# A change to a kernel

A Trainium2 kernel in Tile. Each change is traced through the code before it is run; then its result is given, and at the end why.

## The reference

~~~python
import numpy as np
import jax
import jax.numpy as jnp
def _softmax(x, axis=-1):
    return jax.nn.softmax(x, axis=axis)
def _gelu(x):
    return jax.nn.gelu(x, approximate=True)
def _silu(x):
    return jax.nn.silu(x)
def _sigmoid(x):
    return jax.nn.sigmoid(x)
def _layernorm(x, axis=-1, eps=1e-05):
    m = jnp.mean(x, axis=axis, keepdims=True)
    v = jnp.var(x, axis=axis, keepdims=True)
    return (x - m) / jnp.sqrt(v + eps)
def _scatter_add(tgt, idx, src, axis=0):
    return tgt.at[idx].add(src)
def _segment_sum(src, seg, n):
    return jax.ops.segment_sum(src, seg, n)
kernel_name = 'mk_seq_preln_d1_jaxref_r4_f75eec'
def setup_inputs(seed: int=0):
    np.random.seed(seed)
    _w = jnp.asarray
    def _L0_attn_setup():
        import jax, jax.numpy as jnp
        import numpy as np
        D_IN = 256
        D_OUT = 256
        key = jax.random.key(seed)
        kx, kq, kk, kv = jax.random.split(key, 4)
        x = jax.random.normal(kx, (4, 512, D_IN), dtype=jnp.float32)
        s = 1.0 / np.sqrt(D_IN)
        Wq = jax.random.uniform(kq, (D_IN, D_OUT), jnp.float32, -s, s)
        Wk = jax.random.uniform(kk, (D_IN, D_OUT), jnp.float32, -s, s)
        Wv = jax.random.uniform(kv, (D_IN, D_OUT), jnp.float32, -s, s)
        return {'x': x, 'Wq': Wq, 'Wk': Wk, 'Wv': Wv}
    _L0_attn_in = _L0_attn_setup()
    def _L0_ffn_setup():
        import jax, jax.numpy as jnp
        import numpy as np
        B, S, H = (2, 512, 256)
        E_ROUTED = 8
        TOP_K = 2
        I = 512
        key = jax.random.key(seed)
        ks = jax.random.split(key, 9)
        s = 0.02
        return {'x': jax.random.normal(ks[0], (B, S, H), dtype=jnp.float32), 'shared_gate': jax.random.normal(ks[1], (I, H), dtype=jnp.float32) * s, 'shared_up': jax.random.normal(ks[2], (I, H), dtype=jnp.float32) * s, 'shared_down': jax.random.normal(ks[3], (H, I), dtype=jnp.float32) * s, 'gate_w': jax.random.normal(ks[4], (E_ROUTED, H, I), dtype=jnp.float32) * s, 'up_w': jax.random.normal(ks[5], (E_ROUTED, H, I), dtype=jnp.float32) * s, 'down_w': jax.random.normal(ks[6], (E_ROUTED, I, H), dtype=jnp.float32) * s, 'router_w': jax.random.normal(ks[7], (E_ROUTED, H), dtype=jnp.float32) * s, 'routing_bias': jnp.zeros((E_ROUTED,), dtype=jnp.float32)}
    _L0_ffn_in = _L0_ffn_setup()
    _d = {'L0_attn_x': _L0_attn_in['x'], 'L0_attn_Wq': _L0_attn_in['Wq'], 'L0_attn_Wk': _L0_attn_in['Wk'], 'L0_attn_Wv': _L0_attn_in['Wv'], 'L0_ffn_shared_gate': _L0_ffn_in['shared_gate'], 'L0_ffn_shared_up': _L0_ffn_in['shared_up'], 'L0_ffn_shared_down': _L0_ffn_in['shared_down'], 'L0_ffn_gate_w': _L0_ffn_in['gate_w'], 'L0_ffn_up_w': _L0_ffn_in['up_w'], 'L0_ffn_down_w': _L0_ffn_in['down_w'], 'L0_ffn_router_w': _L0_ffn_in['router_w'], 'L0_ffn_routing_bias': _L0_ffn_in['routing_bias']}
    _x0 = _d['L0_attn_x']
    _d['L0_attn_x'] = jax.random.normal(jax.random.fold_in(jax.random.key(seed), 1), (8, 512, 256), dtype=_x0.dtype)
    del _x0
    return _d
def reference(L0_attn_x, L0_attn_Wq, L0_attn_Wk, L0_attn_Wv, L0_ffn_shared_gate, L0_ffn_shared_up, L0_ffn_shared_down, L0_ffn_gate_w, L0_ffn_up_w, L0_ffn_down_w, L0_ffn_router_w, L0_ffn_routing_bias):
    def _L0_attn_ref(x, Wq, Wk, Wv):
        import jax, jax.numpy as jnp
        import numpy as np
        D_IN = 256
        D_OUT = 256
        n = x.shape[1]
        q = jnp.einsum('bnd,de->bne', x, Wq)
        k = jnp.einsum('bnd,de->bne', x, Wk)
        v = jnp.einsum('bnd,de->bne', x, Wv)
        scores = jnp.einsum('bqe,bke->bqk', q, k)
        causal = jnp.tril(jnp.ones((n, n), dtype=bool))
        scores = jnp.where(causal, scores, -jnp.inf)
        attn = jax.nn.softmax(scores / jnp.sqrt(jnp.float32(k.shape[-1])), axis=-1)
        return jnp.einsum('bqk,bke->bqe', attn, v)
    def _L0_ffn_ref(x, shared_gate, shared_up, shared_down, gate_w, up_w, down_w, router_w, routing_bias):
        import jax, jax.numpy as jnp
        import numpy as np
        B, S, H = (2, 512, 256)
        E_ROUTED = 8
        TOP_K = 2
        I = 512
        b, s, h = x.shape
        shared = jnp.einsum('bsi,hi->bsh', jax.nn.silu(jnp.einsum('bsh,ih->bsi', x, shared_gate)) * jnp.einsum('bsh,ih->bsi', x, shared_up), shared_down)
        logits = jnp.einsum('bsh,eh->bse', x, router_w) + routing_bias
        probs = jax.nn.sigmoid(logits)
        scores, indices = jax.lax.top_k(probs, TOP_K)
        scores = scores / jnp.sum(scores, axis=-1, keepdims=True)
        t = b * s
        xf = x.reshape(t, h)
        idx = indices.reshape(t, TOP_K)
        sc = scores.reshape(t, TOP_K)
        w = jnp.zeros((t, E_ROUTED), dtype=x.dtype)
        w = w.at[jnp.arange(t)[:, None], idx].add(sc)
        g = jax.nn.silu(jnp.einsum('th,ehi->tei', xf, gate_w))
        u = jnp.einsum('th,ehi->tei', xf, up_w)
        combined = jnp.einsum('tei,eih,te->th', g * u, down_w, w)
        return shared + combined.reshape(b, s, h)
    x = L0_attn_x
    x = x + _L0_attn_ref(_layernorm(x, axis=-1), L0_attn_Wq, L0_attn_Wk, L0_attn_Wv)
    x = x + _L0_ffn_ref(_layernorm(x, axis=-1), L0_ffn_shared_gate, L0_ffn_shared_up, L0_ffn_shared_down, L0_ffn_gate_w, L0_ffn_up_w, L0_ffn_down_w, L0_ffn_router_w, L0_ffn_routing_bias)
    return x
_drawn_inputs = setup_inputs
def setup_inputs(seed=0):
    import zlib
    import numpy as np
    out = dict(_drawn_inputs(seed))
    spreads = {'L0_ffn_routing_bias': (0.0, 0.8)}
    factors = {'L0_ffn_gate_w': 3.398,
     'L0_ffn_up_w': 3.355,
     'L0_ffn_down_w': 3.355,
     'L0_ffn_router_w': 3.923,
     'L0_ffn_shared_gate': 2.858,
     'L0_ffn_shared_up': 2.692,
     'L0_ffn_shared_down': 2.703}
    for name, (base, spread) in spreads.items():
        noise = np.random.default_rng([zlib.crc32(name.encode()), seed]).standard_normal(out[name].shape)
        drawn = base * np.exp(spread * noise) if base else spread * noise
        out[name] = jnp.asarray(drawn.astype(out[name].dtype))
    for name, factor in factors.items():
        out[name] = (out[name] * factor).astype(out[name].dtype)
    return out
~~~

## The kernel

This version passes the check below. Lines that stand in the diff are not repeated here, as marked.

~~~python
from contextlib import ExitStack
import concourse.bass as bass
# ... lines 3 to 18 stand in the diff
    tc: tile.TileContext,
    x: bass.AP,
    wq: bass.AP,
    wk: bass.AP,
    wv: bass.AP,
    sh_gate: bass.AP,
    sh_up: bass.AP,
    sh_down: bass.AP,
    gate_w: bass.AP,
    up_w: bass.AP,
    down_w: bass.AP,
    router: bass.AP,
    r_bias: bass.AP,
    out: bass.AP,
):
# ... lines 34 to 60 stand in the diff
        nc.scalar.dma_start(out=t, in_=w.rearrange("(c p) e -> p c e", p=P))
        w_qkv.append(t)
    wq_sb, wk_sb, wv_sb = w_qkv
    r_sb = const.tile([P, ND, E], F32, tag="router", name="r_sb")
    nc.scalar.dma_start(out=r_sb, in_=router.rearrange("(c p) e -> p c e", p=P))
# ... lines 66 to 281 stand in the diff
    import concourse.tile as _tile
    from concourse import mybir as _mybir
    from concourse.bass_utils import run_bass_kernel_spmd as _run
    given = {k: _np.asarray(v) for k, v in inputs.items()}
    laid = {
        "x": given["L0_attn_x"],
        "wq": given["L0_attn_Wq"],
        "wk": given["L0_attn_Wk"],
        "wv": given["L0_attn_Wv"],
        "sh_gate": given["L0_ffn_shared_gate"].T,
        "sh_up": given["L0_ffn_shared_up"].T,
        "sh_down": given["L0_ffn_shared_down"].T,
        "gate_w": given["L0_ffn_gate_w"],
        "up_w": given["L0_ffn_up_w"],
        "down_w": given["L0_ffn_down_w"],
        "router": given["L0_ffn_router_w"].T,
        "r_bias": given["L0_ffn_routing_bias"].reshape(1, -1),
    }
    nc = _bacc.Bacc("TRN2", target_bir_lowering=False, num_devices=1)
    arrays, args = {}, []
    for name, a in laid.items():
        a = _np.ascontiguousarray(a)
        arrays[f"in_{name}_dram"] = a
        args.append(nc.dram_tensor(f"in_{name}_dram", a.shape, _mybir.dt.from_np(a.dtype), kind="ExternalInput").ap())
    out = nc.dram_tensor("out_0_dram", given["L0_attn_x"].shape, F32, kind="ExternalOutput").ap()
    with _tile.TileContext(nc) as tc:
        kernel_body(tc, *args, out)
    r = _run(nc, [arrays], core_ids=[0])
    return r.results[0]["out_0_dram"]
~~~

## The check

Each version is built for the chip and then run in the instruction-level simulator with its race detector on. The run must end, and the outputs must be finite and agree with the reference within bounds. A version can fail by a data race, a semaphore race, a deadlock, NaN or inf, wrong values, a read of memory that it has not written, or a refusal by the build. The simulator fills memory that was never written with NaN and refuses most reads of bytes that still belong to an earlier tile. Tile gives a tile its slot at its first write; tiles of one tag take their slots in the order in which the code first writes them, while other ready work may be reordered; a deadlock over slots is found when the kernel is built.

## Change 1, to the kernel above

~~~diff
--- before.py
+++ after.py
@@ -3,16 +3,19 @@
 import concourse.tile as tile
 from concourse import mybir
 from concourse.bass import ds, ts
-from concourse.masks import make_causal_mask, make_identity
+from concourse.masks import make_causal_mask, make_identity, make_upper_triangular
 from concourse._compat import with_exitstack
 F32 = mybir.dt.float32
+I32 = mybir.dt.int32
 AF = mybir.ActivationFunctionType
 ALU = mybir.AluOpType
 AX = mybir.AxisListType
 PSUM = bass.MemoryType.PSUM
+DRAM = bass.MemoryType.DRAM
 P = 128
 EPS = 1e-5
 MASKED = -1e30
+IN_TABLE = "the table's entries are worked out below from counts of tokens, and lie within these bounds for any counts"
 @with_exitstack
 def kernel_body(
     ctx: ExitStack,
@@ -34,27 +37,30 @@
     nc = tc.nc
     B, S, D = x.shape
     E, _, I = gate_w.shape
+    TOP = 2
     NT = S // P
     ND = D // P
     NI = I // P
     NALL = B * NT
+    T = B * S
+    NS = (TOP * T + E * (P - 1)) // P
+    ROWS = E * T + NS * P
+    WE = 2 * ND * I + NI * D
+    EARLY = B // 2
     RS = 1.0 / D ** 0.5
     assert D == 256, "the scale of the scores is a power of two, so it goes into q exactly"
     const = ctx.enter_context(tc.tile_pool(name="const", bufs=1))
     keep = ctx.enter_context(tc.tile_pool(name="keep", bufs=1))
-    weights = ctx.enter_context(tc.tile_pool(name="weights", bufs=3))
-    work = ctx.enter_context(tc.tile_pool(name="work", bufs=2))
     small = ctx.enter_context(tc.tile_pool(name="small", bufs=4))
+    dram = ctx.enter_context(tc.tile_pool(name="dram", bufs=1, space=DRAM))
     ps_t = ctx.enter_context(tc.tile_pool(name="ps_t", bufs=2, space=PSUM))
     ps_m = ctx.enter_context(tc.tile_pool(name="ps_m", bufs=4, space=PSUM))
     ps_o = ctx.enter_context(tc.tile_pool(name="ps_o", bufs=2, space=PSUM))
-    xs = [keep.tile([P, NT, D], F32, tag=f"x{b}", name=f"x{b}") for b in range(B)]
-    hTs = [keep.tile([P, ND, S], F32, tag=f"hT{b}", name=f"hT{b}") for b in range(B)]
-    def load_x(b):
-        src = x[b].rearrange("(c p) d -> p c d", p=P)
-        for c in range(NT):
-            nc.sync.dma_start(out=xs[b][:, c, :], in_=src[:, c, :])
-    load_x(0)
+    rows_h = dram.tile([ROWS, D], F32, tag="rows_h", name="rows_h")
+    rows_y = dram.tile([NS * P, D], F32, tag="rows_y", name="rows_y")
+    x2_d = [dram.tile([P, NT, D], F32, tag=f"x2d{b}", name=f"x2d{b}") for b in range(B)]
+    sh_d = [dram.tile([P, NT, D], F32, tag=f"shd{b}", name=f"shd{b}") for b in range(EARLY)]
+    hT_d = {b: dram.tile([P, ND, S], F32, tag=f"hTd{b}", name=f"hTd{b}") for b in range(EARLY, B)}
     w_qkv = []
     for n, w in (("q", wq), ("k", wk), ("v", wv)):
         t = const.tile([P, ND, D], F32, tag=f"w{n}", name=f"w{n}")
@@ -66,216 +72,404 @@
     bias_sb = const.tile([P, NT, E], F32, tag="bias", name="bias_sb")
     for c in range(NT):
         nc.scalar.dma_start(out=bias_sb[:, c, :], in_=r_bias.to_broadcast([P, E]))
-    for b in range(1, B):
-        load_x(b)
     ident = const.tile([P, P], F32, tag="ident", name="ident")
     make_identity(nc, ident)
     causal = const.tile([P, P], F32, tag="causal", name="causal")
     make_causal_mask(nc, causal, MASKED)
     minus_half = const.tile([P, NT], F32, tag="mhalf", name="minus_half")
     nc.gpsimd.memset(minus_half, -0.5)
-    order = const.tile([P, NALL, E], F32, tag="order", name="order")
+    before = const.tile([P, P], F32, tag="before", name="before")
+    make_upper_triangular(nc, before, 1.0, diag=False)
+    ones = const.tile([P, P], F32, tag="ones", name="ones")
+    nc.gpsimd.memset(ones, 1.0)
+    order = const.tile([P, NT, E], F32, tag="order", name="order")
+    base = const.tile([P, NT, E], F32, tag="base", name="base")
     for e in range(E):
         nc.gpsimd.memset(order[:, :, e : e + 1], float(E - e))
-    logits = keep.tile([P, NALL, E], F32, tag="logits", name="logits")
-    w_ffn = {}
-    def load_ffn(e):
-        g, u, d = (sh_gate, sh_up, sh_down) if e == 0 else (gate_w[e - 1], up_w[e - 1], down_w[e - 1])
-        wg = weights.tile([P, ND, I], F32, tag="wg", name=f"wg{e}")
-        wu = weights.tile([P, ND, I], F32, tag="wu", name=f"wu{e}")
-        wd = weights.tile([P, NI, D], F32, tag="wd", name=f"wd{e}")
-        nc.sync.dma_start(out=wg, in_=g.rearrange("(c p) i -> p c i", p=P))
-        nc.sync.dma_start(out=wu, in_=u.rearrange("(c p) i -> p c i", p=P))
-        nc.sync.dma_start(out=wd, in_=d.rearrange("(c p) h -> p c h", p=P))
-        w_ffn[e] = (wg, wu, wd)
-    def stats_of(mv, b, c):
+        nc.gpsimd.memset(base[:, :, e : e + 1], float(e * T))
+    steps = const.tile([P, E, NALL], F32, tag="steps", name="steps")
+    nc.gpsimd.iota(steps, pattern=[[0, E], [P, NALL]], base=0, channel_multiplier=0,
+                   allow_small_or_imprecise_dtypes=True)
+    slot_no = const.tile([P, NS, E], F32, tag="slot_no", name="slot_no")
+    nc.gpsimd.iota(slot_no, pattern=[[1, NS], [0, E]], base=0, channel_multiplier=0,
+                   allow_small_or_imprecise_dtypes=True)
+    w_all = keep.tile([P, E * WE], F32, tag="w_all", name="w_all")
+    w_sh = keep.tile([P, WE], F32, tag="w_sh", name="w_sh")
+    def load_expert(dst, g, u, d):
+        gu = ND * I
+        nc.sync.dma_start(out=dst[:, :gu].rearrange("p (c i) -> p c i", c=ND), in_=g.rearrange("(c p) i -> p c i", p=P))
+        nc.sync.dma_start(out=dst[:, gu : 2 * gu].rearrange("p (c i) -> p c i", c=ND), in_=u.rearrange("(c p) i -> p c i", p=P))
+        nc.sync.dma_start(out=dst[:, 2 * gu :].rearrange("p (c h) -> p c h", c=NI), in_=d.rearrange("(c p) h -> p c h", p=P))
+    run = keep.tile([P, NT + 1, E], F32, tag="run", name="run")
+    nc.gpsimd.memset(run, 0.0)
+    hots = [keep.tile([P, NALL, E], F32, tag=f"hot{r}", name=f"hot{r}") for r in range(TOP)]
+    tops = [keep.tile([P, NALL], F32, tag=f"top{r}", name=f"top{r}") for r in range(TOP)]
+    slots = [keep.tile([P, NALL], F32, tag=f"slot{r}", name=f"slot{r}") for r in range(TOP)]
+    def stats_of(mv, src, c):
         st = small.tile([P, 6], F32, tag="bnst", name="bnst")
-        nc.vector.bn_stats(out=st, in_=xs[b][:, c, :])
+        nc.vector.bn_stats(out=st, in_=src)
         nc.vector.bn_aggr(out=mv[:, c, :], in_=st)
-    def normalized_T(mv, b, dst):
+    def rstd_of(mv):
         var = small.tile([P, NT], F32, tag="var", name="var")
         nc.vector.tensor_scalar_add(var, mv[:, :, 1], EPS)
         rstd = small.tile([P, NT], F32, tag="rstd", name="rstd")
         nc.gpsimd.tensor_tensor(out=rstd, in0=var, in1=minus_half, op=ALU.pow)
-        xn = work.tile([P, NT, D], F32, tag="xn", name="xn")
-        for c in range(NT):
-            nc.vector.tensor_scalar(
-                out=xn[:, c, :], in0=xs[b][:, c, :],
-                scalar1=mv[:, c, 0:1], scalar2=rstd[:, c : c + 1],
-                op0=ALU.subtract, op1=ALU.mult,
-            )
-        for k in range(ND):
-            pt = ps_t.tile([P, S], F32, tag="t", name="pt")
-            for c in range(NT):
-                nc.tensor.transpose(pt[:, ts(c, P)], xn[:, c, ts(k, P)], ident)
-            nc.scalar.copy(dst[:, k, :], pt)
-    def project(b):
-        mv = small.tile([P, NT, 2], F32, tag="mv", name="mv")
-        for c in range(NT):
-            stats_of(mv, b, c)
-        xT = work.tile([P, ND, S], F32, tag="xT", name="xT")
-        normalized_T(mv, b, xT)
-        qT = work.tile([P, ND, S], F32, tag="qT", name="qT")
-        kT = work.tile([P, ND, S], F32, tag="kT", name="kT")
-        v = work.tile([P, NT, D], F32, tag="v", name="v")
-        for w, dst in ((wq_sb, qT), (wk_sb, kT)):
-            for m in range(ND):
-                pm = ps_m.tile([P, S], F32, tag="m", name="pm")
+        return rstd
+    with ExitStack() as first:
+        work = first.enter_context(tc.tile_pool(name="work", bufs=2))
+        def load_x(b):
+            t = work.tile([P, NT, D], F32, tag="x", name=f"x{b}", bufs=2)
+            src = x[b].rearrange("(c p) d -> p c d", p=P)
+            for c in range(NT):
+                nc.sync.dma_start(out=t[:, c, :], in_=src[:, c, :])
+            return t
+        def normalized_T(mv, xb, dst, tag, bufs):
+            rstd = rstd_of(mv)
+            rows = []
+            for c in range(NT):
+                xn = work.tile([P, D], F32, tag=tag, name=tag, bufs=bufs)
+                nc.vector.tensor_scalar(
+                    out=xn, in0=xb[:, c, :],
+                    scalar1=mv[:, c, 0:1], scalar2=rstd[:, c : c + 1],
+                    op0=ALU.subtract, op1=ALU.mult,
+                )
+                rows.append(xn)
+            for k in range(ND):
+                pt = ps_t.tile([P, S], F32, tag="t", name="pt")
+                for c in range(NT):
+                    nc.tensor.transpose(pt[:, ts(c, P)], rows[c][:, ts(k, P)], ident)
+                nc.scalar.copy(dst[:, k, :], pt)
+            return rows
+        def project(xb):
+            mv = small.tile([P, NT, 2], F32, tag="mv", name="mv")
+            for c in range(NT):
+                stats_of(mv, xb[:, c, :], c)
+            xT = work.tile([P, ND, S], F32, tag="xT", name="xT", bufs=1)
+            normalized_T(mv, xb, xT, "xn", 4)
+            qT = work.tile([P, ND, S], F32, tag="qT", name="qT")
+            kT = work.tile([P, ND, S], F32, tag="kT", name="kT")
+            v = work.tile([P, NT, D], F32, tag="v", name="v")
+            for w, dst in ((wq_sb, qT), (wk_sb, kT)):
+                for m in range(ND):
+                    pm = ps_m.tile([P, S], F32, tag="m", name="pm")
+                    for k in range(ND):
+                        nc.tensor.matmul(
+                            pm, lhsT=w[:, k, ts(m, P)], rhs=xT[:, k, :],
+                            start=(k == 0), stop=(k == ND - 1),
+                        )
+                    if dst is qT:
+                        nc.scalar.activation(dst[:, m, :], pm, AF.Copy, scale=RS)
+                    else:
+                        nc.vector.tensor_copy(dst[:, m, :], pm)
+            for c in range(NT):
+                pm = ps_m.tile([P, D], F32, tag="m", name="pm")
                 for k in range(ND):
                     nc.tensor.matmul(
-                        pm, lhsT=w[:, k, ts(m, P)], rhs=xT[:, k, :],
+                        pm, lhsT=xT[:, k, ts(c, P)], rhs=wv_sb[:, k, :],
                         start=(k == 0), stop=(k == ND - 1),
                     )
-                if dst is qT:
-                    nc.scalar.activation(dst[:, m, :], pm, AF.Copy, scale=RS)
-                else:
-                    nc.vector.tensor_copy(dst[:, m, :], pm)
-        for c in range(NT):
-            pm = ps_m.tile([P, D], F32, tag="m", name="pm")
+                nc.vector.tensor_copy(v[:, c, :], pm)
+            return qT, kT, v
+        def scores(i, qT, kT):
+            n = (i + 1) * P
+            sc = ps_m.tile([P, S], F32, tag="m", name="sc")
             for k in range(ND):
                 nc.tensor.matmul(
-                    pm, lhsT=xT[:, k, ts(c, P)], rhs=wv_sb[:, k, :],
+                    sc[:, :n], lhsT=qT[:, k, ts(i, P)], rhs=kT[:, k, :n],
                     start=(k == 0), stop=(k == ND - 1),
                 )
-            nc.vector.tensor_copy(v[:, c, :], pm)
-        return qT, kT, v
-    def scores(i, qT, kT):
-        n = (i + 1) * P
-        sc = ps_m.tile([P, S], F32, tag="m", name="sc")
-        for k in range(ND):
-            nc.tensor.matmul(
-                sc[:, :n], lhsT=qT[:, k, ts(i, P)], rhs=kT[:, k, :n],
-                start=(k == 0), stop=(k == ND - 1),
+            nc.vector.tensor_tensor(out=sc[:, ts(i, P)], in0=sc[:, ts(i, P)], in1=causal, op=ALU.add)
+            top = small.tile([P, 1], F32, tag="top", name="top")
+            nc.vector.tensor_reduce(out=top, in_=sc[:, :n], axis=AX.X, op=ALU.max, negate=True)
+            ex = work.tile([P, S], F32, tag="ex", name="ex")
+            tot = small.tile([P, 1], F32, tag="tot", name="tot")
+            nc.scalar.activation(ex[:, :n], sc[:, :n], AF.Exp, bias=top, accum_out=tot)
+            inv = small.tile([P, 1], F32, tag="inv", name="inv")
+            nc.vector.reciprocal(inv, tot)
+            return ex, inv
+        def attend(xb, i, ex, inv, v, mv):
+            n = (i + 1) * P
+            pt = ps_t.tile([P, S], F32, tag="t", name="pt")
+            for j in range(i + 1):
+                nc.tensor.transpose(pt[:, ts(j, P)], ex[:, ts(j, P)], ident)
+            exT = work.tile([P, S], F32, tag="exT", name="exT")
+            nc.scalar.copy(exT[:, :n], pt[:, :n])
+            av = ps_o.tile([P, D], F32, tag="o", name="av")
+            for j in range(i + 1):
+                nc.tensor.matmul(
+                    av, lhsT=exT[:, ts(j, P)], rhs=v[:, j, :], start=(j == 0), stop=(j == i)
+                )
+            nc.vector.scalar_tensor_tensor(
+                out=xb[:, i, :], in0=av, scalar=inv, in1=xb[:, i, :], op0=ALU.mult, op1=ALU.add
             )
-        nc.vector.tensor_tensor(out=sc[:, ts(i, P)], in0=sc[:, ts(i, P)], in1=causal, op=ALU.add)
-        top = small.tile([P, 1], F32, tag="top", name="top")
-        nc.vector.tensor_reduce(out=top, in_=sc[:, :n], axis=AX.X, op=ALU.max, negate=True)
-        ex = work.tile([P, S], F32, tag="ex", name="ex", bufs=3)
-        tot = small.tile([P, 1], F32, tag="tot", name="tot")
-        nc.scalar.activation(ex[:, :n], sc[:, :n], AF.Exp, bias=top, accum_out=tot)
-        inv = small.tile([P, 1], F32, tag="inv", name="inv")
-        nc.vector.reciprocal(inv, tot)
-        return ex, inv
-    def attend(b, i, ex, inv, v, mv):
-        n = (i + 1) * P
-        pt = ps_t.tile([P, S], F32, tag="t", name="pt")
-        for j in range(i + 1):
-            nc.tensor.transpose(pt[:, ts(j, P)], ex[:, ts(j, P)], ident)
-        exT = work.tile([P, S], F32, tag="exT", name="exT")
-        nc.scalar.copy(exT[:, :n], pt[:, :n])
-        av = ps_o.tile([P, D], F32, tag="o", name="av")
-        for j in range(i + 1):
-            nc.tensor.matmul(
-                av, lhsT=exT[:, ts(j, P)], rhs=v[:, j, :], start=(j == 0), stop=(j == i)
-            )
-        nc.vector.scalar_tensor_tensor(
-            out=xs[b][:, i, :], in0=av, scalar=inv, in1=xs[b][:, i, :], op0=ALU.mult, op1=ALU.add
-        )
-        stats_of(mv, b, i)
-    def route(b):
-        pl = ps_o.tile([P, NT, E], F32, tag="o", name="pl")
-        for c in range(NT):
-            for k in range(ND):
-                nc.tensor.matmul(
-                    pl[:, c, :], lhsT=hTs[b][:, k, ts(c, P)], rhs=r_sb[:, k, :],
-                    start=(k == 0), stop=(k == ND - 1),
-                )
-        nc.vector.tensor_tensor(out=logits[:, ts(b, NT), :], in0=pl, in1=bias_sb, op=ALU.add)
-    made = project(0)
-    for e in range(3):
-        load_ffn(e)
-    for b in range(B):
-        qT, kT, v = made
-        mv = small.tile([P, NT, 2], F32, tag="mv2", name="mv2")
-        sc = scores(0, qT, kT)
-        for i in range(NT):
-            ahead = scores(i + 1, qT, kT) if i + 1 < NT else None
-            if ahead is None and b + 1 < B:
-                made = project(b + 1)
-            attend(b, i, *sc, v, mv)
-            sc = ahead
-        normalized_T(mv, b, hTs[b])
-        route(b)
+            stats_of(mv, xb[:, i, :], i)
+        def route(b, hT):
+            pl = ps_o.tile([P, NT, E], F32, tag="o", name="pl")
+            for c in range(NT):
+                for k in range(ND):
+                    nc.tensor.matmul(
+                        pl[:, c, :], lhsT=hT[:, k, ts(c, P)], rhs=r_sb[:, k, :],
+                        start=(k == 0), stop=(k == ND - 1),
+                    )
+            wide = [P, NT, E]
+            prob = small.tile(wide, F32, tag="prob", name="prob")
+            nc.vector.tensor_tensor(out=prob, in0=pl, in1=bias_sb, op=ALU.add)
+            nc.scalar.activation(prob, prob, AF.Exp, scale=-1.0)
+            nc.vector.tensor_scalar_add(prob, prob, 1.0)
+            nc.vector.reciprocal(prob, prob)
+            here = ts(b, NT)
+            for r in range(TOP):
+                top, hot = tops[r][:, here], hots[r][:, here, :]
+                nc.vector.tensor_reduce(out=top, in_=prob, axis=AX.X, op=ALU.max)
+                nc.vector.tensor_tensor(
+                    out=hot, in0=prob, in1=top.unsqueeze(2).to_broadcast(wide), op=ALU.is_equal
+                )
+                nc.vector.tensor_tensor(out=hot, in0=hot, in1=order, op=ALU.mult)
+                win = small.tile([P, NT], F32, tag="win", name="win")
+                nc.vector.tensor_reduce(out=win, in_=hot, axis=AX.X, op=ALU.max)
+                nc.vector.tensor_tensor(
+                    out=hot, in0=order, in1=win.unsqueeze(2).to_broadcast(wide), op=ALU.is_equal
+                )
+                if r == 0:
+                    nc.vector.scalar_tensor_tensor(
+                        out=prob, in0=hot, scalar=-2.0, in1=prob, op0=ALU.mult, op1=ALU.add
+                    )
+            mask = small.tile(wide, F32, tag="mask", name="mask")
+            nc.vector.tensor_tensor(out=mask, in0=hots[0][:, here, :], in1=hots[1][:, here, :], op=ALU.add)
+            if b:
+                nc.vector.tensor_copy(run[:, 0, :], run[:, NT, :])
+            for c in range(NT):
+                nc.vector.tensor_tensor(out=run[:, c + 1, :], in0=run[:, c, :], in1=mask[:, c, :], op=ALU.add)
+            pp = ps_o.tile(wide, F32, tag="o", name="pp")
+            nc.tensor.matmul(pp, lhsT=before, rhs=mask, start=True, stop=False)
+            nc.tensor.matmul(pp, lhsT=ones, rhs=run[:, :NT, :], start=False, stop=True)
+            place = small.tile(wide, F32, tag="place", name="place")
+            nc.vector.tensor_tensor(out=place, in0=pp, in1=base, op=ALU.add)
+            at = small.tile([P, TOP, NT], I32, tag="at", name="at")
+            for r in range(TOP):
+                pick = small.tile(wide, F32, tag="pick", name="pick")
+                nc.vector.tensor_tensor(out=pick, in0=place, in1=hots[r][:, here, :], op=ALU.mult)
+                nc.vector.tensor_reduce(out=slots[r][:, here], in_=pick, axis=AX.X, op=ALU.add)
+                nc.vector.tensor_copy(at[:, r, :], slots[r][:, here])
+            return at
+        def dispatch(at, rows):
+            for c in range(NT):
+                for r in range(TOP):
+                    nc.gpsimd.indirect_dma_start(
+                        out=rows_h[:, :], out_offset=bass.IndirectOffsetOnAxis(ap=at[:, r, c : c + 1], axis=0),
+                        in_=rows[c], in_offset=None,
+                    )
+        def shared_beside(b, half, hT):
+            n = S // 2
+            at = ds(half * n, n)
+            gu = ND * I
+            hid = work.tile([P, NI, n], F32, tag="hid", name="hid", bufs=1)
+            for m in range(NI):
+                pg = ps_m.tile([P, 2, n], F32, tag="m", name="pg")
+                for w in range(2):
+                    for k in range(ND):
+                        nc.tensor.matmul(
+                            pg[:, w, :], lhsT=w_sh[:, ds(w * gu + k * I + m * P, P)], rhs=hT[:, k, at],
+                            start=(k == 0), stop=(k == ND - 1),
+                        )
+                sg = work.tile([P, n], F32, tag="sg", name="sg")
+                nc.scalar.activation(sg, pg[:, 0, :], AF.Tanh, scale=0.5)
+                nc.vector.scalar_tensor_tensor(
+                    out=sg, in0=sg, scalar=1.0, in1=pg[:, 0, :], op0=ALU.add, op1=ALU.mult
+                )
+                nc.vector.tensor_tensor(out=hid[:, m, :], in0=pg[:, 1, :], in1=sg, op=ALU.mult)
+            for j in range(n // P):
+                po = ps_o.tile([P, D], F32, tag="o", name="po")
+                for m in range(NI):
+                    nc.tensor.matmul(
+                        po, lhsT=hid[:, m, ts(j, P)], rhs=w_sh[:, ds(2 * gu + m * D, D)],
+                        start=(m == 0), stop=(m == NI - 1),
+                    )
+                sh = work.tile([P, D], F32, tag="sh", name="sh")
+                nc.scalar.activation(sh, po, AF.Copy, scale=0.5)
+                nc.sync.dma_start(out=sh_d[b][:, half * (n // P) + j, :], in_=sh)
+        xb = load_x(0)
+        made = project(xb)
+        load_expert(w_sh, sh_gate, sh_up, sh_down)
+        waiting = []
+        for b in range(B):
+            qT, kT, v = made
+            nxt = load_x(b + 1) if b + 1 < B else None
+            if b < E:
+                load_expert(w_all[:, ts(b, WE)], gate_w[b], up_w[b], down_w[b])
+            mv = small.tile([P, NT, 2], F32, tag="mv2", name="mv2")
+            sc = scores(0, qT, kT)
+            for i in range(NT):
+                ahead = scores(i + 1, qT, kT) if i + 1 < NT else None
+                if ahead is None and nxt is not None:
+                    made = project(nxt)
+                attend(xb, i, *sc, v, mv)
+                sc = ahead
+            nc.sync.dma_start(out=x2_d[b], in_=xb)
+            hT = work.tile([P, ND, S], F32, tag="hT", name="hT", bufs=3)
+            rows = normalized_T(mv, xb, hT, "hn", 8)
+            dispatch(route(b, hT), rows)
+            if b < EARLY:
+                waiting += [(b, 0, hT), (b, 1, hT)]
+            else:
+                nc.sync.dma_start(out=hT_d[b], in_=hT)
+            if waiting:
+                shared_beside(*waiting.pop(0))
+        while waiting:
+            shared_beside(*waiting.pop(0))
+    pc = ps_o.tile([P, E], F32, tag="o", name="pc")
+    nc.tensor.matmul(pc, lhsT=ones, rhs=run[:, NT, :], start=True, stop=True)
+    count = keep.tile([P, E], F32, tag="count", name="count")
+    nc.vector.tensor_copy(count, pc)
+    more = keep.tile([P, E, NALL], F32, tag="more", name="more")
+    nc.vector.tensor_tensor(
+        out=more, in0=count.unsqueeze(2).to_broadcast([P, E, NALL]), in1=steps, op=ALU.is_gt
+    )
+    tiles = keep.tile([P, E], F32, tag="tiles", name="tiles")
+    nc.vector.tensor_reduce(out=tiles, in_=more, axis=AX.X, op=ALU.add)
+    ends = keep.tile([P, E], F32, tag="ends", name="ends")
+    nc.vector.tensor_tensor_scan(ends, ones[:, :E], tiles, 0.0, ALU.mult, ALU.add)
+    by_tile = [P, NS, E]
+    past = keep.tile(by_tile, F32, tag="past", name="past")
+    nc.vector.tensor_tensor(out=past, in0=ends.unsqueeze(1).to_broadcast(by_tile), in1=slot_no, op=ALU.is_le)
+    whose = keep.tile([P, NS], F32, tag="whose", name="whose")
+    nc.vector.tensor_reduce(out=whose, in_=past, axis=AX.X, op=ALU.add)
+    nc.vector.tensor_tensor(out=past, in0=past, in1=tiles.unsqueeze(1).to_broadcast(by_tile), op=ALU.mult)
+    start = keep.tile([P, NS], F32, tag="start", name="start")
+    nc.vector.tensor_reduce(out=start, in_=past, axis=AX.X, op=ALU.add)
+    nc.vector.tensor_tensor(out=start, in0=slot_no[:, :, 0], in1=start, op=ALU.subtract)
+    nc.vector.tensor_scalar(out=start, in0=start, scalar1=float(P), scalar2=None, op0=ALU.mult)
+    table = keep.tile([P, 2, NS], I32, tag="table", name="table")
+    nc.vector.scalar_tensor_tensor(
+        out=table[:, 0, :], in0=whose, scalar=float(T), in1=start, op0=ALU.mult, op1=ALU.add
+    )
+    nc.vector.tensor_scalar(
+        out=table[:, 1, :], in0=whose, scalar1=float(E - 1), scalar2=float(WE), op0=ALU.min, op1=ALU.mult
+    )
     wide = [P, NALL, E]
-    prob = keep.tile(wide, F32, tag="prob", name="prob")
-    nc.scalar.activation(prob, logits, AF.Exp, scale=-1.0)
-    nc.vector.tensor_scalar_add(prob, prob, 1.0)
-    nc.vector.reciprocal(prob, prob)
-    tops, hots = [], []
-    for r in range(2):
-        top = keep.tile([P, NALL], F32, tag=f"top{r}", name=f"top{r}")
-        nc.vector.tensor_reduce(out=top, in_=prob, axis=AX.X, op=ALU.max)
-        hot = keep.tile(wide, F32, tag=f"hot{r}", name=f"hot{r}")
-        nc.vector.tensor_tensor(
-            out=hot, in0=prob, in1=top.unsqueeze(2).to_broadcast(wide), op=ALU.is_equal
-        )
-        nc.vector.tensor_tensor(out=hot, in0=hot, in1=order, op=ALU.mult)
-        first = keep.tile([P, NALL], F32, tag=f"first{r}", name=f"first{r}")
-        nc.vector.tensor_reduce(out=first, in_=hot, axis=AX.X, op=ALU.max)
-        nc.vector.tensor_tensor(
-            out=hot, in0=order, in1=first.unsqueeze(2).to_broadcast(wide), op=ALU.is_equal
-        )
-        if r == 0:
-            nc.vector.scalar_tensor_tensor(
-                out=prob, in0=hot, scalar=-2.0, in1=prob, op0=ALU.mult, op1=ALU.add
-            )
-        tops.append(top)
-        hots.append(hot)
+    shift = keep.tile([P, E], F32, tag="shift", name="shift")
+    nc.vector.tensor_tensor(out=shift, in0=ends, in1=tiles, op=ALU.subtract)
+    nc.vector.scalar_tensor_tensor(
+        out=shift, in0=shift, scalar=float(P), in1=base[:, 0, :], op0=ALU.mult, op1=ALU.subtract
+    )
     both = keep.tile([P, NALL], F32, tag="both", name="both")
     nc.vector.tensor_tensor(out=both, in0=tops[0], in1=tops[1], op=ALU.add)
     nc.vector.reciprocal(both, both)
-    for top, hot in zip(tops, hots):
-        nc.vector.tensor_tensor(out=top, in0=top, in1=both, op=ALU.mult)
-        nc.vector.tensor_tensor(
-            out=hot, in0=hot, in1=top.unsqueeze(2).to_broadcast(wide), op=ALU.mult
-        )
-    share = keep.tile(wide, F32, tag="share", name="share")
-    nc.vector.tensor_tensor(out=share, in0=hots[0], in1=hots[1], op=ALU.add)
-    def hidden(e, b):
-        wg, wu, _ = w_ffn[e]
-        hid = work.tile([P, NI, S], F32, tag="hid", name="hid")
+    lies = []
+    for r in range(TOP):
+        moved = keep.tile(wide, F32, tag="moved", name="moved")
+        nc.vector.tensor_tensor(out=moved, in0=hots[r], in1=shift.unsqueeze(1).to_broadcast(wide), op=ALU.mult)
+        by = keep.tile([P, NALL], F32, tag="by", name="by")
+        nc.vector.tensor_reduce(out=by, in_=moved, axis=AX.X, op=ALU.add)
+        lie = keep.tile([P, NALL], I32, tag=f"lie{r}", name=f"lie{r}")
+        nc.vector.tensor_tensor(out=lie, in0=slots[r], in1=by, op=ALU.add)
+        nc.vector.tensor_tensor(out=tops[r], in0=tops[r], in1=both, op=ALU.mult)
+        lies.append(lie)
+    late = ctx.enter_context(tc.tile_pool(name="late", bufs=2))
+    gu = ND * I
+    def fetch(t):
+        row = nc.sync.value_load(table[0:1, 0, t : t + 1])
+        row = nc.s_assert_within(row, 0, ROWS - P, skip_runtime_bounds_check_because=IN_TABLE)
+        h = late.tile([P, D], F32, tag="h", name="h", bufs=4)
+        nc.sync.dma_start(out=h, in_=rows_h[ds(row, P), :])
+        return h
+    def expert_up(t, h):
+        w = nc.tensor.value_load(table[0:1, 1, t : t + 1])
+        w = nc.s_assert_within(w, 0, (E - 1) * WE, skip_runtime_bounds_check_because=IN_TABLE)
+        pt = ps_t.tile([P, D], F32, tag="t", name="pt")
+        for k in range(ND):
+            nc.tensor.transpose(pt[:, ts(k, P)], h[:, ts(k, P)], ident)
+        hT = late.tile([P, D], F32, tag="hTt", name="hTt")
+        nc.scalar.copy(hT, pt)
+        pg = ps_m.tile([P, I], F32, tag="m", name="pg")
+        pu = ps_m.tile([P, I], F32, tag="m", name="pu")
+        for dst, off in ((pg, 0), (pu, gu)):
+            for k in range(ND):
+                nc.tensor.matmul(
+                    dst, lhsT=hT[:, ts(k, P)], rhs=w_all[:, ds(w + (off + k * I), I)],
+                    start=(k == 0), stop=(k == ND - 1),
+                )
+        sg = late.tile([P, I], F32, tag="sgt", name="sgt")
+        nc.scalar.activation(sg, pg, AF.Silu)
+        hid = late.tile([P, I], F32, tag="hidt", name="hidt")
+        nc.vector.tensor_tensor(out=hid, in0=pu, in1=sg, op=ALU.mult)
+        return w, hid
+    def expert_down(t, w, hid):
+        pt = ps_t.tile([P, I], F32, tag="t", name="pt")
+        for m in range(NI):
+            nc.tensor.transpose(pt[:, ts(m, P)], hid[:, ts(m, P)], ident)
+        hidT = late.tile([P, I], F32, tag="hidT", name="hidT")
+        nc.vector.tensor_copy(hidT, pt)
+        po = ps_o.tile([P, D], F32, tag="o", name="po")
+        for m in range(NI):
+            nc.tensor.matmul(
+                po, lhsT=hidT[:, ts(m, P)], rhs=w_all[:, ds(w + (2 * gu + m * D), D)],
+                start=(m == 0), stop=(m == NI - 1),
+            )
+        y = late.tile([P, D], F32, tag="y", name="y", bufs=3)
+        nc.vector.tensor_copy(y, po)
+        nc.sync.dma_start(out=rows_y[ts(t, P), :], in_=y)
+    AHEAD = 3
+    fetched = [fetch(t) for t in range(AHEAD)]
+    pending = None
+    for t in range(NS):
+        if t + AHEAD < NS:
+            fetched.append(fetch(t + AHEAD))
+        up = expert_up(t, fetched[t])
+        if pending is not None:
+            expert_down(*pending)
+        pending = (t, *up)
+    expert_down(*pending)
+    def hidden(b):
+        hT = late.tile([P, ND, S], F32, tag="hTl", name="hTl")
+        nc.sync.dma_start(out=hT, in_=hT_d[b])
+        hid = late.tile([P, NI, S], F32, tag="hidl", name="hidl")
         for m in range(NI):
             pg = ps_m.tile([P, S], F32, tag="m", name="pg")
             pu = ps_m.tile([P, S], F32, tag="m", name="pu")
-            for w, dst in ((wg, pg), (wu, pu)):
+            for dst, off in ((pg, 0), (pu, gu)):
                 for k in range(ND):
                     nc.tensor.matmul(
-                        dst, lhsT=w[:, k, ts(m, P)], rhs=hTs[b][:, k, :],
+                        dst, lhsT=w_sh[:, ds(off + k * I + m * P, P)], rhs=hT[:, k, :],
                         start=(k == 0), stop=(k == ND - 1),
                     )
-            sg = work.tile([P, S], F32, tag="sg", name="sg", bufs=3)
+            sg = late.tile([P, S], F32, tag="sgl", name="sgl", bufs=3)
             nc.scalar.activation(sg, pg, AF.Silu)
             nc.vector.tensor_tensor(out=hid[:, m, :], in0=pu, in1=sg, op=ALU.mult)
         return hid
-    def down(e, b, hid):
-        wd = w_ffn[e][2]
+    def total(b, c, sh):
+        n = b * NT + c
+        x2 = late.tile([P, D], F32, tag="x2", name="x2", bufs=3)
+        nc.sync.dma_start(out=x2, in_=x2_d[b][:, c, :])
+        for r in range(TOP):
+            g = late.tile([P, D], F32, tag=f"g{r}", name=f"g{r}", bufs=3)
+            nc.gpsimd.indirect_dma_start(
+                out=g, out_offset=None, in_=rows_y[:, :],
+                in_offset=bass.IndirectOffsetOnAxis(ap=lies[r][:, n : n + 1], axis=0),
+            )
+            nc.vector.scalar_tensor_tensor(
+                out=x2, in0=g, scalar=tops[r][:, n : n + 1], in1=x2, op0=ALU.mult, op1=ALU.add
+            )
+        nc.vector.tensor_tensor(out=x2, in0=sh, in1=x2, op=ALU.add)
+        nc.sync.dma_start(out=out[b, ts(c, P), :], in_=x2)
+    def early_total(b, c):
+        sh = late.tile([P, D], F32, tag="shl", name="shl", bufs=3)
+        nc.sync.dma_start(out=sh, in_=sh_d[b][:, c, :])
+        total(b, c, sh)
+    def down(b, hid):
         for c in range(NT):
             po = ps_o.tile([P, D], F32, tag="o", name="po")
             for m in range(NI):
                 nc.tensor.matmul(
-                    po, lhsT=hid[:, m, ts(c, P)], rhs=wd[:, m, :],
+                    po, lhsT=hid[:, m, ts(c, P)], rhs=w_sh[:, ds(2 * gu + m * D, D)],
                     start=(m == 0), stop=(m == NI - 1),
                 )
-            acc = xs[b][:, c, :]
-            if e == 0:
-                nc.vector.tensor_tensor(out=acc, in0=po, in1=acc, op=ALU.add)
-            else:
-                nc.vector.scalar_tensor_tensor(
-                    out=acc, in0=po, scalar=share[:, b * NT + c, e - 1 : e], in1=acc,
-                    op0=ALU.mult, op1=ALU.add,
-                )
-            if e == E:
-                nc.sync.dma_start(out=out[b, ts(c, P), :], in_=acc)
-    pending = None
-    for e in range(E + 1):
-        for b in range(B):
-            hid = hidden(e, b)
-            if pending is not None:
-                down(*pending)
-            pending = (e, b, hid)
-            if b == 0 and 3 <= e + 2 <= E:
-                load_ffn(e + 2)
-    down(*pending)
+            total(b, c, po)
+    for b in range(EARLY, B):
+        hid = hidden(b)
+        for c in range(NT):
+            early_total(b - EARLY, c)
+        down(b, hid)
 def kernel(**inputs):
     import numpy as _np
     import concourse.bacc as _bacc
~~~

### Trace

1. The hunks, in order.
- Imports and constants: `make_upper_triangular`, `I32`, `DRAM`, and the string `IN_TABLE`.
- Pools: `weights` goes, `dram` comes. DRAM tiles are `rows_h`, `rows_y`, `x2_d`, `sh_d` and `hT_d`. `work` is scoped inside `first`, and `late` opens after it.
- Constants: `before`, `ones`, `base`, `steps`, `slot_no`. Resident weights: `w_all`, `w_sh`. Routing state: `run`, `hots`, `tops`, `slots`.
- First phase: attention per batch, routing per batch, scatter of normalized rows, and half the shared FFN (feed-forward part) via Tanh.
- Middle: counts, `table`, `shift`, `lies`.
- Second phase: 71 gathered expert tiles through register offsets, then the rest of the shared FFN and the final sum.

2. Sizes: B=8, S=512, D=256, E=8, I=512, NT=4, ND=2, NI=4, NALL=32, T=4096. NS = (8192 + 1016) // 128 = 71. ROWS = 32768 + 9088 = 41856. WE = 2048 + 1024 = 3072.

3. Does the first phase fit in SBUF? Bytes per partition, padded to 32:
- `const`: 6144 + 64 + 128 + 2048 (ident, causal, before, ones) + 32 + 256 + 1024 + 2272 = 11968.
- `keep`: 98304 + 12288 + 160 + 2048 + 512 + 32 + 1024 + 64 + 2272 + 576 + 576 + 32 + 128 + 1024 + 128 + 256 = 119424.
- `small`: 832 × 4 = 3328.
- `work`: x 8192, xn 4096, hn 8192, xT 4096, q/k/v 24576, ex and exT 8192, hid 4096, sg and sh 4096, hT 12288, which gives 77824.
The sum is 212544. The Trainium skill's SBUF page gives about 208 KiB usable, 212992 bytes. It fits by a few hundred bytes. `late` totals 56320, less than `work`. PSUM is 2 + 4 + 2 = 8 banks, and `pg` of `[P, 2, n]` is exactly 2 KiB.

4. Can `hT` with `bufs=3` lock up? Pops are b0:(0,0), b1:(0,1), b2:(1,0), b3:(1,1), b4:(2,0), b5:(2,1), b6:(3,0), b7:(3,1). When hT3 is written, hT1 and hT2 are live, so three slots serve. At b=4, hT2 and hT3 are live beside hT4. At b=5, hT2 waits for (2,1) and hT3 for both halves, while hT4 needs only `route` and its store. Slots come from a free pool, so hT5 takes hT4's slot. Never more than three are live, and the suspicion closes.

5. Other rings. `x` has two slots, and x(b+2) needs x(b) after its store and its normalization. `hn` has eight, and four rows per batch wait for their scatters. `ex` has two, and `attend` frees one before the next `scores` but one. `fetched` keeps h(t) to h(t+3), and `bufs=4` holds four. The write of h(t+3) needs h(t-1), whose transposes were issued in the previous trip. None closes a cycle.

6. Accumulation groups. `pg[:, w, :]` runs two whole groups one after the other in one bank. The second start clears bits but not data, and the first group is finished. `pp` is one group of two matmuls over the same 32 columns. `pl` groups likewise finish one before the next starts.

7. Places within experts. With `before[k, p] = 1` for k < p, the first matmul counts earlier tokens of the chunk. `run[:, c, :]` holds per-partition counts of earlier chunks, and `ones` sums them. For b=0, `run[:, 0, :]` is the memset zero. For b>0 it is copied from `run[:, NT, :]`. `base` adds e·4096. All integers are below 2^24, so the fp32 arithmetic is exact. The two one-hot choices differ because of the -2.0. The slots of each expert are distinct and dense: e·4096 to e·4096 + count − 1.

8. Table. `tiles` = ceil(count/128), `ends` is its running sum, and `whose` counts ends ≤ t. `start` is 128 × (t − tiles of finished experts). The row is whose·4096 + start. For t past all real tiles, whose=8 and row = 32768 + 128·(t − total), at most 41728 = ROWS − 128. The weight offset is capped at 7·3072. Bounds hold. `shift` = 128·(ends − tiles) − 4096e maps a slot to its row in `rows_y`, as `lies` needs.

9. Shared halves. Tanh gives g·(1+tanh(g/2))·u, and `scale=0.5` at the end gives silu(g)·u through the down weights. Batches 0 to 3 go through `sh_d`, and 4 to 7 through `hT_d`. `early_total(b - EARLY, c)` covers 0 to 3 once each. Each vector instruction here has at most one PSUM tensor input: `po` with `x2`, or `pg` or `pu` with `sg`.

10. Ordering through DRAM. Scatters write `out=rows_h[:, :]`, and fetches read `rows_h[ds(row, P), :]` from the same tile. Dependencies are recorded on the tile, and the scatters name all of it, so every fetch waits for the scatters. The same holds for `rows_y` before the gathers. The `table` loads on SP and PE follow its vector writes. No unordered pair appears.

11. Who writes the rows each fetch reads? The only writer of `rows_h` is `dispatch`. It makes 8·4·2 = 64 scatters of 128 rows, 8192 rows in all, out of 41856. No memset or zeroing DMA touches `rows_h`. A fetch always takes 128 rows. If an expert has, say, 1000 rows, its eighth tile takes rows 896 to 1023 of its region, and 24 of them have no writer. Could all tiles be exactly full? That needs every count to be a multiple of 128. Even then 64 tiles are real, and NS=71 leaves t=64 to 70 reading from row 32768 on. No slot reaches that region, since slots stay below 8·4096. As 71 tiles hold 9088 rows and only 8192 were scattered, at least 896 unwritten rows are fetched for any routing.

12. What follows? Memory never written holds NaN, so the rows fetched for h include NaN rows. `nc.sync.dma_start(out=h, ...)` reads them. If nothing objects to that read, `nc.tensor.transpose(pt[:, ts(k, P)], h[:, ts(k, P)], ident)` puts them in `pt`, and `nc.scalar.copy(hT, pt)` reads them. They would then pass through the matmuls, Silu and `y`.

13. Do they reach the output? As pure data movement the transpose keeps NaN in the padding token's column, and each padding token owns its output row, which `lies` never names. As a product with the identity, 0·NaN would spread over real tokens of a partial tile. The Trainium skill calls it a matmul with a transpose mode and does not settle NaN there. In either case NaN is present on the way, in the rows of `rows_h` that the fetches read, and nothing masks it before Silu. The check counts NaN as a failure.

14. Weighing. Space, slots, table arithmetic and ordering close. The unwritten padding of `rows_h` remains and is certain for any routing. It is the same event as a read of unwritten memory, but its visible form is NaN on the first engine work over a padded tile. The remaining doubt is whether NaN in DRAM padding that no output uses is objected to. The forecast is a failure by NaN on the way.

Verdict before the run: it produces NaN or inf (chance of passing: 30 in 100).

### Result

The version produced NaN or inf.

~~~text
NonfiniteError: rows_h_75 has 17152 nan elements, 52.34375%
~~~

## Trying a fix

Step 11 found it: `dispatch` alone writes `rows_h`, and `fetch` takes 128 rows. 17152 elements are 67 rows of 256, or 52.34375% of 128·256, so that read has 61 written rows. Every row needs a finite value before the scatters.

~~~diff
--- before.py
+++ after.py
@@ -292,4 +292,8 @@
         made = project(xb)
         load_expert(w_sh, sh_gate, sh_up, sh_down)
+        blank = work.tile([P, D], F32, tag="sh", name="blank")
+        nc.gpsimd.memset(blank, 0.0)
+        for n in range(ROWS // P):
+            nc.sync.dma_start(out=rows_h[ts(n, P), :], in_=blank)
         waiting = []
         for b in range(B):
~~~

ROWS is 41856, so 327 stores of 128 rows zero `rows_h` exactly. Each scatter names the whole tile and waits for them, so real rows survive. `blank` shares the tag `sh` at the same size, so the spare bytes stay. Padding rows become finite and unused, and `rows_y` is fully written. The new risks are 327 more DMAs and a later fault that the stop hid, in register offsets or gathers. Chance of passing: 82 in 100.

The patched version gave wrong values.

~~~text
output 0 (8, 512, 256): relative error 1.377e+00 (under 2e-2 is asked for); farthest at (3, 145, 143): 5.695452690124512 for -4.853230953216553
~~~

### A second try, on top of the first

The unwritten rows of `rows_h` are gone: the run now ends with finite output. A second fault, which the first one hid, shows as relative error 1.377e+00 against 2e-2, farthest in batch 3. Before the loop, `xb = load_x(0)`. Each trip b binds `nxt` to the tile of b + 1 and `project(nxt)` makes its q, k and v, but no line gives `nxt` to `xb`. So for b = 1 to 7, `attend` adds this batch's attention into the tile of batch 0, on top of the earlier sums. `x2_d[b]` and `normalized_T` take that tile, so the residual, the routing and both feed-forward parts are wrong in seven batches of eight. The old `xs[b]` was indexed; the change dropped that. The tile has to advance once a trip, after its last use.

~~~diff
--- before.py
+++ after.py
@@ -314,4 +314,5 @@
             rows = normalized_T(mv, xb, hT, "hn", 8)
             dispatch(route(b, hT), rows)
+            xb = nxt
             if b < EARLY:
                 waiting += [(b, 0, hT), (b, 1, hT)]
~~~

After `dispatch`, nothing in the trip reads `xb`, so each batch now adds into its own rows. No space is added. Tag `x` keeps two live tiles, b and b + 1; batch b + 2 waits for b's store and its normalization, neither of which needs the new tile, so no cycle arises. In the last trip `nxt` is None and unused. Table, slots and shared halves recount correctly; a wrong value in register offsets is the remaining risk. Chance of passing: 91 in 100.

The patched version passed the check.

Both faults are cured. The second run shows that zeroing `rows_h` clears the NaN; the third shows that `xb = nxt` mends the wrong values. The patched version was not run on a chip. The zeroing adds more order than is needed: every scatter waits for 327 stores, though 71 fetches read 9088 of 41856 rows. A narrower place is after the counts: each expert's tail and the spare tiles. "Padding rows become finite and unused" is wrong on the second word: the expert matmuls still read them; only `lies` leaves them out.

## Why change 1 failed

Every row that a whole-tile read takes needs a writer; the stated check supplies the rule, since memory never written holds NaN. The kernel before the change had no such rows: nothing was scattered, and each expert ran over the whole batches in `hTs`, which `normalized_T` fills.

The second rule is that a loop variable which stands for an indexed list must move on every trip. `xs[b]` named the right tile by itself.

Harm from the padding on a chip is unclear: `lies` never names a padding row.

The trace in hindsight. Step 11 decided it.

Step 5 is false: "x(b+2) needs x(b) after its store and its normalization". In the failing version it held for no b. Every trip used batch 0's tile, so that tile kept one slot until the last trip, and each later load took the other slot once `project` had read the tile before it. The trace missed this second fault; the second run showed it with the padding already zeroed, and the patched version makes the sentence true.

Step 3: "`late` totals 56320" should be 64512, still below 77824.

Step 14: "its visible form is NaN on the first engine work over a padded tile" is wrong; the message names `rows_h`, the source of the fetch DMA.

The first result settles the doubt in step 14: NaN padding is objected to. Step 13 left NaN in the transpose open, and it stays open.

To carry over. When rows are scattered by computed counts and read back in whole tiles, compare rows written with rows read, padding and spare tiles included. When a per-batch list becomes one loop variable, check that it is reassigned on every trip.
